# A change to a kernel

A Trainium2 kernel in Tile. Each change is traced through the code before it is run; then its result is given, and at the end why.

## The reference

~~~python
import numpy as np
import jax
import jax.numpy as jnp
def _softmax(x, axis=-1):
    return jax.nn.softmax(x, axis=axis)
def _gelu(x):
    return jax.nn.gelu(x, approximate=True)
def _silu(x):
    return jax.nn.silu(x)
def _sigmoid(x):
    return jax.nn.sigmoid(x)
def _layernorm(x, axis=-1, eps=1e-5):
    m = jnp.mean(x, axis=axis, keepdims=True)
    v = jnp.var(x, axis=axis, keepdims=True)
    return (x - m) / jnp.sqrt(v + eps)
def _scatter_add(tgt, idx, src, axis=0):
    return tgt.at[idx].add(src)
def _segment_sum(src, seg, n):
    return jax.ops.segment_sum(src, seg, n)
kernel_name = 'mk_adj_preln_d2_adj_512_f6270d'
def setup_inputs(seed: int = 0):
    np.random.seed(seed)
    _w = jnp.asarray
    def _rec_inputs():
        import jax
        import jax.numpy as jnp
        _gk = jax.random.key(seed)
        x = -0.0002928 + 1 * jax.random.normal(jax.random.fold_in(_gk, 1), (4096, 512), jnp.float32)
        _a = jax.random.bernoulli(jax.random.fold_in(_gk, 2), 0.00390625, (4096, 4096))
        _a = jnp.logical_or(_a, jnp.swapaxes(_a, -1, -2))
        _a = jnp.logical_or(_a, jnp.eye(4096, dtype=bool))
        _af = _a.astype(jnp.float32)
        _af = _af * jax.random.uniform(jax.random.fold_in(_gk, 3), (4096, 4096), jnp.float32, 0.05, 1)
        adj = _af
        return x, adj
    x, adj = _rec_inputs()
    def _L0_gnn_setup():
        import jax, jax.numpy as jnp
        import numpy as np
        N = 8192
        DIN = 512
        DOUT = 512
        key = jax.random.key(seed)
        k1, k2, k3 = jax.random.split(key, 3)
        x = jax.random.normal(k1, (N, DIN), dtype=jnp.float32)
        adj = jax.random.uniform(k2, (N, N), dtype=jnp.float32)
        W = jax.random.normal(k3, (DIN, DOUT), dtype=jnp.float32) * (1.0 / np.sqrt(DIN))
        b = jnp.zeros((DOUT,), dtype=jnp.float32)
        return {'x': x, 'adj': adj, 'W': W, 'b': b}
    _L0_gnn_all = _L0_gnn_setup()
    _L0_gnn_in = {k: v for k, v in _L0_gnn_all.items() if k in ('W', 'b', )}
    del _L0_gnn_all
    def _L1_gnn_setup():
        import jax, jax.numpy as jnp
        import numpy as np
        ALPHA = 0.2
        NEG_INF = -1000000000000.0
        key = jax.random.key(seed)
        k1, k2, k3, k4, k5 = jax.random.split(key, 5)
        N, F = (4096, 512)
        inp = jax.random.normal(k1, (N, F), dtype=jnp.float32)
        adj = jax.random.randint(k2, (N, N), 0, 2).astype(jnp.float32)
        W = jax.random.normal(k3, (F, F), dtype=jnp.float32) * (1.414 / np.sqrt(F))
        a = jax.random.normal(k4, (2 * F, 1), dtype=jnp.float32) * 0.05
        wtrans = jax.random.normal(k5, (2 * F, F), dtype=jnp.float32) * (1.414 / np.sqrt(1.5 * F))
        return {'inp': inp, 'adj': adj, 'W': W, 'a': a, 'wtrans': wtrans}
    _L1_gnn_all = _L1_gnn_setup()
    _L1_gnn_in = {k: v for k, v in _L1_gnn_all.items() if k in ('W', 'a', 'wtrans', )}
    del _L1_gnn_all
    return {
        "x": x,
        "adj": adj,
        "L0_gnn_W": _L0_gnn_in["W"],
        "L0_gnn_b": _L0_gnn_in["b"],
        "L1_gnn_W": _L1_gnn_in["W"],
        "L1_gnn_a": _L1_gnn_in["a"],
        "L1_gnn_wtrans": _L1_gnn_in["wtrans"],
    }
def reference(x, adj, L0_gnn_W, L0_gnn_b, L1_gnn_W, L1_gnn_a, L1_gnn_wtrans):
    import jax
    import jax.numpy as jnp
    def _L0_gnn_ref(x, adj, W, b):
        import jax, jax.numpy as jnp
        import numpy as np
        N = 8192
        DIN = 512
        DOUT = 512
        rowsum = adj.sum(axis=1)
        d_inv_sqrt = jnp.where(rowsum > 0, rowsum ** (-0.5), 0.0)
        normalized_adj = d_inv_sqrt[:, None] * adj * d_inv_sqrt[None, :]
        support = normalized_adj @ x
        out = support @ W + b
        return jax.nn.relu(out)
    def _L1_gnn_ref(inp, adj, W, a, wtrans):
        import jax, jax.numpy as jnp
        import numpy as np
        ALPHA = 0.2
        NEG_INF = -1000000000000.0
        F_out = W.shape[1]
        h = inp @ W
        Wh1 = h @ a[:F_out, :]
        Wh2 = h @ a[F_out:, :]
        e = jax.nn.leaky_relu(Wh1 + Wh2.T, ALPHA)
        mask = adj > 0
        attention = jax.nn.softmax(jnp.where(mask, e, NEG_INF), axis=1)
        negative_attention = -jax.nn.softmax(jnp.where(mask, -e, NEG_INF), axis=1)
        h_prime = attention @ inp
        h_prime_negative = negative_attention @ inp
        h_prime_double = jnp.concatenate([h_prime, h_prime_negative], axis=1)
        new_h_prime = h_prime_double @ wtrans
        return jax.nn.elu(new_h_prime)
    h = jnp.maximum(_layernorm(x, axis=-1), 0.0)
    x = x + _L0_gnn_ref(h, adj, L0_gnn_W, L0_gnn_b)
    h = jnp.maximum(_layernorm(x, axis=-1), 0.0)
    x = x + _L1_gnn_ref(h, adj, L1_gnn_W, L1_gnn_a, L1_gnn_wtrans)
    return x
~~~

## The kernel

This version passes the check below. Parts that the changes do not touch are left out, as marked.

~~~python
from contextlib import ExitStack
from functools import partial
import concourse.bass as bass
import concourse.tile as tile
from concourse import bass_isa, mybir
from concourse._compat import with_exitstack
F32 = mybir.dt.float32
U8 = mybir.dt.uint8
U16 = mybir.dt.uint16
I32 = mybir.dt.int32
BF16 = mybir.dt.bfloat16
AF = mybir.ActivationFunctionType
ALU = mybir.AluOpType
AX = mybir.AxisListType
PSUM = bass.MemoryType.PSUM
DRAM = bass.MemoryType.DRAM
P = 128
IB = 512
GROUPS = ((28, 4), (16, 4), (26, 2), (20, 4), (0, 4), (4, 4), (8, 4), (12, 4), (24, 2))
EARLY = {(24, 2): (3,)}
PAIR0 = 16
Y_PARTS = (8, 11, 13)
T_PARTS = (7, 9)
EPS = 1e-5
# ... lines 25 to 35 stand in the diff
MAXS = 40.0
TINY = 2.0**-110
def dense_layer1(
    tc, adj_t, wtrans, out, x1_dram, table, s_all, t_all, ident, ones, load_adj_t, bank
):
    nc = tc.nc
    N, F = out.shape
    NJ, NB, NT, FC = N // P, N // IB, IB // P, F // P
    NP = NJ // 2
    QJ, QR = NJ // NE, N // NE + 1
    nm = {}
    run_max = {}
    with tc.tile_pool(name="inp", bufs=1) as inp_pool, tc.tile_pool(
        name="nm_even", bufs=1
    ) as nm_even, tc.tile_pool(name="nm_odd", bufs=1) as nm_odd, tc.tile_pool(
        name="ain1", bufs=2
    ) as ain, tc.tile_pool(name="mrow", bufs=1) as mrow, tc.tile_pool(
        name="q", bufs=2
    ) as qpool, tc.tile_pool(name="wt", bufs=1) as wt_pool, tc.tile_pool(
        name="rows", bufs=1
    ) as rows, tc.tile_pool(name="tmp", bufs=1) as tmp, tc.tile_pool(
        name="p", bufs=3
    ) as p_pool, tc.tile_pool(name="u", bufs=1) as u_pool, tc.tile_pool(
        name="work1", bufs=1
    ) as work, tc.tile_pool(name="small1", bufs=2) as small:
# ... lines 61 to 65 left out
        for j in range(NJ):
            h = inp_pool.tile([P, F], F32, tag=f"inp{j}", name=f"inp{j}")
            row = j // QJ * QR + j % QJ * P
# ... lines 69 to 88 left out
        row = {}
        def max_unit(b, jp):
            at = load_adj_t(ain, b, jp)
# ... lines 92 to 94 left out
        def make_rows(b):
# ... lines 96 to 105 left out
            top = [tile_of(tmp, f"top{g}") for g in range(2)]
# ... lines 107 to 187 left out
        for jp in range(NP):
# ... lines 189 to 241 left out
):
    nc = tc.nc
    N, F = x.shape
    NJ = N // P
    NP = NJ // 2
    FC = F // P
    RC = N // 4
    NR = N // RB
    NH = NR // 4
    EN = N // NE
    EJ = NJ // NE
    ER = EN + 1
    NC = sum(CHUNKS)
    FIRST = CHUNKS[0] * P
    MID = (CHUNKS[0] + CHUNKS[1]) * P
    LEN = NC * P
    STR = LEN + 2 * P
    RPT = NR // NTAB
# ... lines 260 to 266 stand in the diff
    dram = ctx.enter_context(tc.tile_pool(name="dram", bufs=1, space=DRAM))
    def bank(name):
        return ps.tile([P, 512], F32, tag="ps", name=name)
    ones = const.tile([P, P], F32, name="ones")
    nc.vector.memset(ones, 1.0)
    ident = const.tile([P, P], F32, name="ident")
    with sbuf(name="init", bufs=1) as init:
# ... lines 274 to 276 left out
        while n < P:
            nc.vector.tensor_scalar(column[:, n : 2 * n], column[:, :n], float(n), None, ALU.add)
            n *= 2
        line = bank("line")
        nc.tensor.matmul(line[:, :P], column[0:1, :], ones[0:1, :], start=True, stop=True)
        nc.vector.tensor_tensor(ident, column, line[:, :P], ALU.is_equal)
    ident16 = const.tile([P, P], BF16, name="ident16")
    nc.gpsimd.tensor_copy(ident16, ident)
    d_all = const.tile([P, NJ], F32, name="d_all")
    s_all = const.tile([P, NJ], F32, name="s_all")
    t_all = const.tile([P, NJ], F32, name="t_all")
    base = const.tile([P, 1], F32, name="base")
    nc.vector.tensor_copy(base, line[:, 0:1])
    eighth = const.tile([P, 1], F32, name="eighth")
    nc.vector.memset(eighth, 0.0)
    for e in range(1, NE):
        step = const.tile([P, 1], F32, tag="step", name=f"step{e}")
        nc.vector.tensor_scalar(step, base, e * NH - 0.5, None, ALU.is_gt)
# ... lines 295 to 306 stand in the diff
        dram.tile([NE * ER, ROW], I32, tag=f"table{g}", name=f"table{g}") for g in range(NTAB)
    ]
    s_dram = dram.tile([N], F32, tag="sd", name="sd")
    wa_dram = dram.tile([2, F], F32, tag="wad", name="wad")
    lst_dram = [dram.tile([NH * STR, 1], I32, tag=f"ld{g}", name=f"ld{g}") for g in range(2)]
    def rows_of(g, e):
        return table[g][e * ER : e * ER + EN, :].rearrange("(k p) c -> p k c", p=P)
    def load_adj_t(pool, b, jp):
        at = pool.tile([P, 2, IB], F32, tag="ain", name=f"at{b}_{jp}")
        nc.sync.dma_start(
            out=at,
            in_=adj_t[jp * 2 * P : (jp + 1) * 2 * P, b * IB : (b + 1) * IB].rearrange(
                "(c p) i -> p c i", p=P
# ... lines 320 to 326 stand in the diff
    def window(n):
# ... lines 328 to 350 stand in the diff
        return nc.gpsimd.indirect_dma_start(
            out=lst_dram[g][:, :],
            out_offset=bass.IndirectOffsetOnAxis(ap=off[g][:, e, c : c + 1], axis=0),
            in_=li[e * NH : (e + 1) * NH, :],
            in_offset=None,
        )
    def deal(g):
        src = lst_dram[g].rearrange("(b n) o -> b (n o)", n=STR)
        k = 0
        for n in CHUNKS:
            i = nc.gpsimd.dma_start(
                out=idx[g][:, :, k : k + n],
                in_=src[:, k * P : (k + n) * P].rearrange("b (p k) -> p b k", k=n),
            )
            k += n
        return i
    def mean_var(pool, xt, name, pin):
        st = pool.tile([P, 6], F32, tag="st", name=f"st{name}")
        i = nc.vector.bn_stats(st, xt)
        if pin:
            tc.keep_in_program_order(i)
        mv = pool.tile([P, 2], F32, tag="mv", name=f"mv{name}")
        nc.vector.bn_aggr(mv, st)
        return mv
    others = [g for g in range(NTAB) if g != tab0]
    def put_row(queue, g, j, h):
        return queue.dma_start(
            out=rows_of(g, j // EJ)[:, j % EJ, :ROW_W], in_=h.bitcast(I32)
        )
# ... lines 380 to 386 stand in the diff
                out_offset=None,
                in_=table[2 * n // RPT],
                in_offset=bass.IndirectOffsetOnAxis(
                    ap=idx[n // NH][:, n % NH, c + k : c + k + 1], axis=0
                ),
            )
            if between:
                tc.keep_in_program_order(i)
    def scores(s, z, t):
        n = z.shape[1]
        return nc.vector.tensor_tensor(
            z, t.to_broadcast([P, n, RB]), s.unsqueeze(1).to_broadcast([P, n, RB]), ALU.add
        )
    def exps(z, p, bound=False, pin=False):
# ... lines 401 to 415 stand in the diff
        while half > 2:
            n = half // 2
            nc.vector.tensor_tensor(t[:, :n], t[:, :n], t[:, half - n : half], ALU.add)
            half -= n
        total = pool.tile([P, 2 * RB], F32, tag="total", name=f"total{r}", bufs=bufs)
        nc.vector.tensor_tensor(total, t[:, 0], t[:, 1], ALU.add)
        return total
    def inverse_sums(pool, r, total):
        cs = bank(f"cs{r}")
        nc.tensor.matmul(cs[:, 0:1], total, ones[:, 0:1], start=True, stop=True)
        rl = pool.tile([P, 1], F32, tag="rl", name=f"rl{r}")
        nc.vector.reciprocal(rl, cs[:, 0:1])
# ... lines 428 to 448 stand in the diff
                rank,
                [[-1, EN]],
                base=EN,
                channel_multiplier=0,
                allow_small_or_imprecise_dtypes=True,
            )
            before = pool.tile([P, NE + 1, NH], F32, name="before")
            nc.gpsimd.memset(before[:, 0, :], 0.0)
            for e in range(NE):
                nc.vector.tensor_tensor(
                    before[:, e + 1, :], before[:, e, :], ident[:, e * NH : (e + 1) * NH], ALU.add
                )
            start = pool.tile([NH, 1], F32, name="start")
            nc.gpsimd.iota(
                start,
                [[0, 1]],
                base=0,
                channel_multiplier=STR,
                allow_small_or_imprecise_dtypes=True,
# ... lines 468 to 474 stand in the diff
        for k in (2, 1, 0):
# ... lines 476 to 528 stand in the diff
            nc.gpsimd.partition_broadcast(b_bc, b_row)
        def load_weights(ln_pool):
            a_sb = small.tile([P, 2 * FC], F32, tag="a_sb", name="a_sb", bufs=1)
            tc.keep_in_program_order(nc.scalar.dma_start(out=a_sb, in_=a_cols))
            w1t = []
            for c in range(FC):
                w1t.append(ln_pool.tile([P, F], F32, tag="w1t", name=f"w1t{c}", bufs=FC))
                tc.keep_in_program_order(
# ... lines 537 to 539 left out
        def weight_rows(ln_pool, a_sb, w1t):
            wp = bank("wa_ps")
            for c in range(FC):
# ... lines 543 to 545 left out
            row = ln_pool.tile([2, F], F32, tag="wa_row", name="wa_row", bufs=1)
# ... lines 547 to 550 left out
        def normalize(out, xt, name, pin=False):
# ... lines 552 to 563 left out
        def turn_x(ln_pool, j, pin=False):
            hx = ln_pool.tile([P, F], F32, tag="hx", name=f"hx{j}", bufs=2)
            normalize(hx, xs.pop(j), f"a{j}", pin)
            tp = bank(f"tx{j}")
# ... lines 568 to 583 left out
        def sum_adj(j, pin):
            part = parts[j] = small.tile([P, 4], F32, tag="part", name=f"part{j}")
# ... lines 586 to 603 left out
        def scale(yp, j):
# ... lines 605 to 616 left out
            nc.scalar.activation(y0[j], yp, AF.Copy, scale=d)
        def pack(pool, i0, j0, at, pin=False):
            nj, w = at.shape[1:]
            e, k = j0 // EJ, j0 % EJ
            late = late0 // EJ == e and i0 // TT == tab0
            if late:
                masks[i0] = late_m
            elif k == 0:
                masks[i0] = pool.tile([P, EJ, w], U8, tag="m", name=f"m{i0}_{j0}")
            m = masks[i0][:, k : k + nj]
            if pool is bits_pool:
                nc.scalar.activation(m, at, AF.Sign)
            else:
                i = nc.vector.tensor_scalar(m, at, 0.0, None, ALU.is_gt)
# ... lines 631 to 637 stand in the diff
                    c = late0 % EJ + n_late if late else 0
                    nc.gpsimd.dma_start(
                        out=rows_of(t, e)[
                            :, c:, ROW_W + (a - t * TT) * P // 4 : ROW_W + (b - t * TT) * P // 4
                        ],
                        in_=masks[i0][:, c:, (a - i0) * P : (b - i0) * P].bitcast(I32),
# ... lines 644 to 651 stand in the diff
        def mark():
            while marking:
                tc.keep_in_program_order(marking.pop(0)())
        def load_xr(j):
            xrs[j] = xin.tile([P, F], F32, tag="xr", name=f"xr{j}")
            nc.sync.dma_start(out=xrs[j], in_=x[j * P : (j + 1) * P, :])
        def affine(y, acc, j):
            nc.vector.scalar_tensor_tensor(y, acc, d_all[:, j : j + 1], b_bc, ALU.mult, ALU.add)
# ... lines 660 to 662 left out
        def evict(i0, acc, work, _):
            return {
                i0 + k: affine(new_y(work, i0 + k), a, i0 + k) for k, a in enumerate(acc)
# ... lines 666 to 718 left out
        def spread_s(i0, n):
            rows = bank(f"s_ps{i0}")
            nc.tensor.matmul(rows[:n, :P], s_all[:, i0 : i0 + n], ident, start=True, stop=True)
            row = small.tile([6, P], F32, tag="s_row", name=f"s_row{i0}", bufs=1)
# ... lines 723 to 726 left out
        def load_at(pool, i0, n, j0, nj):
            at = pool.tile([P, nj, n * P], F32, tag="at", name=f"at{i0}_{j0}")
# ... lines 729 to 735 left out
        def multiply(acc, j, at, between=None):
# ... lines 737 to 742 left out
        H = F // 2
# ... lines 744 to 765 left out
        def multiply_blocks(acc, n, jp, at, t):
# ... lines 767 to 784 left out
            for x in range(n // 2):
                p16, p23, p45, _ = acc[x]
                product(x, p16[:, :H], a[:, q, 0, 0], ya[:, :H], True)
                product(x, p16[:, H:], t[:, 1, q], s[:, 0], False)
                product(x, p45[:, :H], a[:, q, 1, 1], s[:, 2], True)
                product(x, p45[:, H:], t[:, 0, q], ya[:, H:], False)
                product(x, p23[:, :H], a[:, q, 1, 0], yb[:, :H], True)
                product(x, p23[:, H:], t[:, 3, q], yb[:, H:], False)
                if not last:
                    seventh(x)
        i0, n = GROUPS[0]
        with sbuf(name="w0", bufs=1) as w0_pool, sbuf(name="ain", bufs=9) as ain, sbuf(name="xs", bufs=5) as x_pool, sbuf(name="at6", bufs=5) as at_pool, sbuf(name="bits6", bufs=3) as bits6, sbuf(name="ln", bufs=3) as ln_pool:
            dummy = ain.tile([P, RC], F32, tag="ain", name="dummy")
            dummy = dummy[:, : NH * STR // P].bitcast(I32)
            nc.gpsimd.memset(dummy, EN)
            for g in range(2):
                nc.gpsimd.dma_start(
                    out=lst_dram[g].rearrange("(p n) o -> p (n o)", p=P), in_=dummy
                )
            zero = ain.tile([P, RC], F32, tag="ain", name="zero")
            zero = zero[:, :ROW].bitcast(I32)
            nc.gpsimd.memset(zero, 0)
            for g in range(NTAB):
                nc.gpsimd.dma_start(
                    out=table[g].rearrange("(e r) c -> e r c", r=ER)[:, EN, :], in_=zero[:NE]
                )
            nc.gpsimd.dma_start(
                out=rows_of(tab0, late0 // EJ)[:, late0 % EJ : late0 % EJ + n_late, :],
                in_=zero.unsqueeze(1).to_broadcast([P, n_late, ROW]),
            )
            w0_sb = w0_pool.tile([P, FC, F], F32, name="w0_sb")
# ... lines 816 to 835 left out
            for j in range(NJ):
# ... lines 837 to 846 left out
                if j == NJ - 8:
                    vectors = load_weights(ln_pool)
                if j == NJ - 2:
                    weight_rows(ln_pool, *vectors)
                turn = partial(turn_x, ln_pool, j + 3, j < 2) if j < NJ - 3 else None
                multiply(acc, j, ats[j], turn)
                if j + 1 < NJ:
                    scale(yps.pop(j + 1), j + 1)
                pack(bits6, i0, j, ats.pop(j), j < 2)
                mark()
        pending = (GROUPS[0], partial(evict, i0, acc))
# ... lines 858 to 874 stand in the diff
            ok = small.tile([P, 8], F32, tag="ok", name="ok", bufs=1)
            nc.gpsimd.memset(ok, 1.0)
            nc.vector.tensor_tensor(listed, listed, count, ALU.is_equal)
            for g in range(2):
                nc.vector.tensor_reduce(ok[:, 4 + g : 5 + g], listed[:, g], AX.X, ALU.min)
            nc.vector.tensor_tensor(room[0], room[0], room[1], ALU.min)
            nc.vector.tensor_scalar(ok[:NH, 0:1], room[0], 0.0, None, ALU.is_ge)
            nc.vector.tensor_reduce(ok[:, 1:2], d_all, AX.X, ALU.min)
            nc.vector.tensor_scalar(ok[:, 1:2], ok[:, 1:2], 0.0, None, ALU.is_gt)
            for g, vec in enumerate((s_all, t_all)):
                sq = small.tile([P, NJ], F32, tag="sq", name=f"sq{g}", bufs=1)
                nc.vector.tensor_tensor(sq, vec, vec, ALU.mult)
                nc.vector.tensor_reduce(ok[:, 2 + g : 3 + g], sq, AX.X, ALU.max)
# ... lines 888 to 898 left out
        def group(b, work, at_pool, sum_pool, step, prod, n_h=2):
            nonlocal pending
            i0, n = GROUPS[b]
# ... lines 902 to 947 left out
        t_pool = rest.enter_context(sbuf(name="t", bufs=1))
        t_tiles = {}
        for k in (1, 0):
            t_tiles[k] = t_pool.tile([P, T_PARTS[k], 3, H], F32, tag=f"t{k}", name=f"t{k}")
        xin = rest.enter_context(sbuf(name="xin", bufs=2))
        make_pool = lists.enter_context(sbuf(name="make", bufs=1))
        with sbuf(name="work0", bufs=2) as work, sbuf(name="sums", bufs=3) as sum_pool, sbuf(name="at", bufs=6) as at_pool:
            def prod(name):
                return work.tile([P, F], F32, tag="q", name=name, bufs=1)
            for b in range(1, len(GROUPS) - 1):
                def step(jp):
                    if jp == 2 and b == 4:
                        make_lists(1)
# ... lines 961 to 968 stand in the diff
            while joining:
                joining.pop(0)()
        lists.close()
        late = lates.enter_context(sbuf(name="late", bufs=1, side="right"))
        late_h = late.tile([P, n_late, ROW_W], F32, name="late_h")
        ut0 = late.tile([P, 2, FC, P], F32, name="ut0")
        s_pair = late.tile([P, P], F32, name="s_pair")
        with sbuf(name="work2", bufs=2) as work, sbuf(name="sums2", bufs=2) as sum_pool, sbuf(name="at2", bufs=4) as at_pool, sbuf(name="scratch", bufs=1) as scratch, sbuf(name="pair", bufs=1) as pair:
            gts, ps0, totals, u0 = {}, {}, {}, {}
            blocks = (2 * PAIR0 + 1, 2 * PAIR0)
            n_block = CHUNKS[0] + CHUNKS[1]
            def row_tile(name):
                return bits_pool.tile([P, 4 * F], U8, tag="m", name=name).bitcast(F32)
            def gather0(a):
                if a < 2:
                    k = 1 - a
                    gt = y_pool.tile([P, Y_PARTS[k] * F], F32, tag=f"y{k}", name=f"g0_{a}")
                else:
                    gt = t_pool.tile([P, T_PARTS[0] * 3 * H], F32, tag="t0", name=f"g0_{a}")
                gt = gt[:, : CHUNKS[a] * ROW].bitcast(I32)
                gts[a] = gt.rearrange("p (k c) -> p k c", c=ROW)
                gather(gts[a], PAIR0, a)
            def parts0(r):
                a = r % 2
                return (gts[a], 0, CHUNKS[a]), (gts[a + 1], CHUNKS[a], CHUNKS[a + 1])
            def s_of0(r):
                return s_pair[:, r % 2 * RB : (r % 2 + 1) * RB]
# ... lines 996 to 1008 stand in the diff
                z = row_tile(f"zl{r}")[:, : n_late * RB].rearrange("p (k c) -> p k c", c=RB)
                tc.keep_in_program_order(
                    scores(s_of0(r), z, late_h[:, :, ROW_T : ROW_T + 1])
                )
                exps(z, p, bound=True)
# ... lines 1014 to 1044 stand in the diff
                turn_u(r, u, ut0)
            def step(jp):
                if jp == 0:
                    nc.scalar.dma_start(
                        out=s_pair,
# ... lines 1050 to 1079 left out
    def sparse_layer1():
        nonlocal make_pool, rank, before, start, verdict
        with ExitStack() as pools:
# ... lines 1083 to 1086 left out
            tmp, small, p_pool = pool("tmp", 1), pool("small1", 2), pool("p", 3)
# ... lines 1088 to 1091 left out
            gath, wgt, us, uts, srow = {}, {}, {}, {PAIR0: ut0}, {}
# ... lines 1093 to 1098 left out
            def join_next():
                if joining:
                    tc.keep_in_program_order(joining.pop(0)())
            def gather1(n, a):
                k = pairs.index(n)
                gt = g_pools[k % 2, a].tile([P, CHUNKS[a], ROW], I32, tag="g", name=f"g{a}_{n}")
                gather(gt, n, a, join_next if 3 < current < 30 else None)
                gath.setdefault(n, []).append(gt)
            def parts(r):
                t = gath[r // 2][r % 2 : r % 2 + 2]
                return (t[0], 0, t[0].shape[1]), (t[1], t[0].shape[1], t[1].shape[1])
# ... lines 1110 to 1116 stand in the diff
                    if r in first:
                        exps(z[:, k : k + n], p[:, k : k + n], pin=True)
                        mask_out(r, p[:, k : k + n], gt[:, :, ROW_W:].bitcast(U8))
                if r not in first:
# ... lines 1121 to 1141 stand in the diff
            def turn(r):
                if r % 2 == 0:
                    uts[r // 2] = ut_pool.tile([P, 2, FC, P], F32, tag="ut", name=f"ut{r // 2}")
                turn_u(r, us.pop(r), uts[r // 2])
            def finish1(j):
                ut = uts.pop(j)
                x1 = work.tile([P, F], F32, tag="x1", name=f"x1_{j}")
                nc.sync.dma_start(out=x1, in_=x1_dram[j])
                po = bank(f"o1_{j}")
                for g in range(2):
                    for c in range(FC):
# ... lines 1153 to 1187 left out
            for k, r in enumerate(order):
# ... lines 1189 to 1205 left out
                if k == 3:
                    lates.close()
                    make_pool = pool("make1", 1)
                    rank, before, start = list_tables(make_pool)
# ... lines 1210 to 1234 left out
def kernel(x, adj, L0_gnn_W, L0_gnn_b, L1_gnn_W, L1_gnn_a, L1_gnn_wtrans):
# ... lines 1236 to 1251 left out
    args = [
        nc.dram_tensor(k, v.shape, mybir.dt.from_np(v.dtype), kind="ExternalInput").ap()
        for k, v in arrays.items()
    ]
    args.append(nc.dram_tensor("out", (n, f), F32, kind="ExternalOutput").ap())
# ... lines 1257 to 1260 left out
~~~

## The check

Each version is built for the chip and then run in the instruction-level simulator with its race detector on. The run must end, and the outputs must be finite and agree with the reference within bounds. A version can fail by a data race, a semaphore race, a deadlock, NaN or inf, wrong values, a read of memory that it has not written, or a refusal by the build. The simulator fills memory that was never written with NaN and refuses most reads of bytes that still belong to an earlier tile. Tile gives a tile its slot at its first write; tiles of one tag take their slots in the order in which the code first writes them, while other ready work may be reordered; a deadlock over slots is found when the kernel is built. The race detector takes semaphore waits and drains, with what follows from them, as order. Queue order serves between TensorE's matmuls and transposes, except in the row-tile case below; on another engine it does not order a compute instruction's write after an earlier compute instruction's read, whatever the distance. It also counts as data races, when nothing orders them, two engines on one PSUM bank and 32-partition quadrant, reads included; two matmuls from different row tiles of one tiling mode into one bank and quadrant; and two Pool instructions in which different Q7 cores both read or both write the same 16 partitions, the cores being counted from each operand's start partition. A wait on an engine's compute instruction covers its earlier compute instructions. Most reads of SBUF or PSUM bytes last written under another tensor's name are refused, padding included.

## Change 1, to the kernel above

~~~diff
--- before.py
+++ after.py
@@ -25,11 +25,18 @@
 ALPHA = 0.2
 NEG = -1e12
 RB = 64
+SB = 32
 NE = 8
-CAPS = (168, 144, 168)
-SHARES = (0.24, 0.163, 0.24)
+CODES = (1, 3, 2, 16, 8, 12, 4)
+CAPS = (88, 40, 88, 152, 88, 40, 88)
+SHARES = (0.104, 0.0297, 0.104, 0.16, 0.104, 0.0297, 0.104)
 NTAB = 8
 CHUNKS = (8, 6, 8)
+ENDS = (5, 3)
+HALVES = (
+    ((0, 1, 2, 3, 4, 8, 9, 10, 11, 12, 13), tuple(range(3, 14))),
+    ((0, 1, 2, 3, 4, 5, 9, 10, 11, 12, 13), tuple(range(11))),
+)
 ROW_T = 512
 ROW_W = 516
 ROW = 644
@@ -260,7 +267,8 @@
     TT = RPT * RB // P
     late0, n_late = GROUPS[-1]
     tab0 = PAIR0 // TT
-    LOFF = (0, CAPS[0], CAPS[0] + CAPS[1])
+    NK = len(CAPS)
+    OUTER, INNER = ENDS[0] * P, ENDS[1] * P
     sbuf = partial(tc.tile_pool, reuse_waits="tile")
     const = ctx.enter_context(sbuf(name="const", bufs=1))
     ps = ctx.enter_context(tc.tile_pool(name="ps", bufs=8, space=PSUM))
@@ -295,12 +303,12 @@
         nc.vector.tensor_tensor(eighth, eighth, step, ALU.add)
     nc.vector.tensor_scalar(base, eighth, float(ER), float(EN), ALU.mult, ALU.add)
     sign = const.tile([P, 1], F32, name="sign")
-    nc.gpsimd.memset(sign[:RB, :], 1.0)
-    nc.gpsimd.memset(sign[RB:, :], -1.0)
-    off = [const.tile([NH, NE, 3], I32, name=f"off{g}") for g in range(2)]
+    for k in range(P // SB):
+        nc.gpsimd.memset(sign[k * SB : (k + 1) * SB, :], (1.0, -1.0)[k % 2])
+    off = [const.tile([NH, NE, NK], I32, name=f"off{g}") for g in range(2)]
     idx = [const.tile([P, NH, NC], I32, name=f"idx{g}") for g in range(2)]
-    count = const.tile([P, 2, 3], F32, name="count")
-    listed = const.tile([P, 2, 3], F32, name="listed")
+    count = const.tile([P, 2, NK], F32, name="count")
+    listed = const.tile([P, 2, NK], F32, name="listed")
     room = [const.tile([NH, 1], F32, name=f"room{g}") for g in range(2)]
     x1_dram = [dram.tile([P, F], F32, tag=f"x1d{j}", name=f"x1d{j}") for j in range(NJ)]
     table = [
@@ -320,7 +328,7 @@
             ),
         )
         return at
-    steps = [(c, r) for c in range(3) for r in range(CAPS[c] // 8)]
+    steps = [(c, r) for c in range(NK) for r in range(CAPS[c] // 8)]
     def place(c, n, side):
         p = SHARES[c]
         return (n + side * 8 * (n * (1 - p)) ** 0.5) / p
@@ -328,23 +336,29 @@
         c, r = steps[n]
         lo = max(8 * r, int(place(c, 8 * r, -1)) // 8 * 8) if r else 0
         return min(lo, EN - 64), min(EN, int(place(c, 8 * r + 8, 1)) // 8 * 8 + 8)
-    def list_round(keys, lst, n):
+    def list_round(g, n):
         c, r = steps[n]
+        if r == 0:
+            keys[g] = make_pool.tile([P, EN], F32, tag="key", name=f"key{g}_{c}")
+            lst[g] = make_pool.tile([P, max(CAPS)], F32, tag="lst", name=f"lst{g}_{c}", bufs=2)
+            nc.vector.scalar_tensor_tensor(
+                keys[g], codes[g], float(CODES[c]), rank, ALU.is_equal, ALU.mult
+            )
         lo, hi = window(n)
-        top = lst[:, LOFF[c] + 8 * r : LOFF[c] + 8 * r + 8]
-        nc.vector.max(top, keys[:, c, lo:hi])
+        key, top = keys[g][:, lo:hi], lst[g][:, 8 * r : 8 * r + 8]
+        nc.vector.max(top, key)
         if r + 1 < CAPS[c] // 8:
-            nc.vector.match_replace(keys[:, c, lo:hi], top, keys[:, c, lo:hi], 0.0)
+            nc.vector.match_replace(key, top, key, 0.0)
     def count_listed(g, c, lst):
         one = make_pool.tile([P, EN], F32, tag="flag16", name=f"listed{g}_{c}")[:, : CAPS[c]]
         nc.vector.tensor_scalar(
-            one, lst[:, LOFF[c] : LOFF[c] + CAPS[c]], 0.0, None, ALU.is_gt
+            one, lst[:, : CAPS[c]], 0.0, None, ALU.is_gt
         )
         nc.vector.tensor_reduce(listed[:, g, c : c + 1], one, AX.X, ALU.add)
     def table_rows(g, c, lst):
-        li = make_pool.tile([P, CAPS[c]], I32, tag=f"li{c}", name=f"li{g}_{c}")
-        src = lst[:, LOFF[c] : LOFF[c] + CAPS[c]]
-        nc.vector.tensor_scalar(li, src, -1.0, base, ALU.mult, ALU.add)
+        li = make_pool.tile([P, max(CAPS)], I32, tag="li", name=f"li{g}_{c}", bufs=2)
+        li = li[:, : CAPS[c]]
+        nc.vector.tensor_scalar(li, lst[:, : CAPS[c]], -1.0, base, ALU.mult, ALU.add)
         return li
     def join(g, li, n):
         c, e = n // NE, n % NE
@@ -380,7 +394,7 @@
     def gather(gt, n, a, between=None):
         c = sum(CHUNKS[:a])
         for k in range(CHUNKS[a]):
-            if between and k % 4 == 2:
+            if between and k % 3 == 1:
                 between()
             i = nc.gpsimd.indirect_dma_start(
                 out=gt[:, k, :],
@@ -401,15 +415,29 @@
         nc.vector.scalar_tensor_tensor(z, z, ALPHA, z, ALU.mult, ALU.max)
         if bound:
             nc.vector.tensor_scalar(z, z, 2 * MAXS, -2 * MAXS, ALU.min, ALU.max)
+        z = z.rearrange("p k (h i) -> p k h i", h=2)
         for g in range(2):
-            i = nc.scalar.activation(p[:, :, g, :], z, AF.Exp, scale=(1.0, -1.0)[g])
+            i = nc.scalar.activation(p[:, :, :, g], z, AF.Exp, scale=(1.0, -1.0)[g])
             if pin:
                 tc.keep_in_program_order(i)
     def mask_out(r, p, mask):
         m = mask[:, :, r % RPT * RB : (r % RPT + 1) * RB]
+        m = m.rearrange("p k (h i) -> p k h i", h=2)
         for g in range(2):
-            e = p[:, :, g, :]
+            e = p[:, :, :, g]
             nc.vector.scalar_tensor_tensor(e, m, 0.0, e, ALU.is_gt, ALU.mult)
+    def half_products(r, u, p, row, chunks, end=True, pin=False):
+        for ks in zip(*chunks):
+            for h, k in enumerate(ks):
+                i = nc.tensor.matmul(
+                    u[h * RB : (h + 1) * RB],
+                    p[:, k, h].rearrange("p g i -> p (g i)"),
+                    row(k),
+                    start=k == HALVES[r % 2][h][0],
+                    stop=end and k == chunks[h][-1],
+                )
+                if pin:
+                    tc.keep_in_program_order(i)
     def tree(pool, r, q, half, tag="tree", bufs=3):
         t = pool.tile([P, half, 2 * RB], F32, tag=tag, name=f"tree{r}", bufs=1)
         nc.vector.tensor_tensor(t, q[:, :half], q[:, half : 2 * half], ALU.add)
@@ -428,21 +456,22 @@
         nc.vector.tensor_tensor(rl, rl, sign, ALU.mult)
         return rl
     def turn_u(r, u, ut):
-        tp = ps.tile([P, FC, 2, RB], F32, tag="ps", name=f"tp{r}")
+        tp = ps.tile([P, FC, 2, 2, SB], F32, tag="ps", name=f"tp{r}")
         for c in range(FC):
             nc.tensor.transpose(
-                tp[:, c].rearrange("p g i -> p (g i)"), u[:, c * P : (c + 1) * P], ident
+                tp[:, c].rearrange("p h g i -> p (h g i)"), u[:, c * P : (c + 1) * P], ident
             )
         for g in range(2):
-            nc.scalar.copy(ut[:, g, :, (r % 2) * RB : (r % 2 + 1) * RB], tp[:, :, g, :])
+            half = ut[:, g, :, (r % 2) * RB : (r % 2 + 1) * RB]
+            nc.scalar.copy(half.rearrange("p c (h i) -> p c h i", h=2), tp[:, :, :, g, :])
     flag_pools, lates = (ctx.enter_context(ExitStack()) for _ in range(2))
     flag_pool = flag_pools.enter_context(sbuf(name="flags", bufs=1, side="right"))
-    flags = [flag_pool.tile([P, EJ * NE, 2 * NH], BF16, name="flags0")]
+    flags = [flag_pool.tile([P, EJ * NE, 4 * NH], BF16, name="flags0")]
     late_mask = lates.enter_context(sbuf(name="late_mask", bufs=1, side="right"))
     late_m = late_mask.tile([P, EJ, TT * P], U8, name="late_m")
     with sbuf(name="y0", bufs=1) as y_pool, sbuf(name="wa", bufs=1) as wa_pool, sbuf(name="bits", bufs=4) as bits_pool, sbuf(name="small0", bufs=4) as small, ExitStack() as rest, ExitStack() as lists:
         list_pool = lists.enter_context(sbuf(name="list", bufs=1, side="right"))
-        flags.append(list_pool.tile([P, EJ * NE, 2 * NH], BF16, name="flags1"))
+        flags.append(list_pool.tile([P, EJ * NE, 4 * NH], BF16, name="flags1"))
         def list_tables(pool):
             rank = pool.tile([P, EN], F32, name="rank")
             nc.gpsimd.iota(
@@ -468,7 +497,7 @@
             )
             return rank, before, start
         rank, before, start = list_tables(list_pool)
-        keys, lst = {}, {}
+        codes, keys, lst = {}, {}, {}
         b_bc = wa_pool.tile([P, F], F32, name="b_bc")
         wa_bc = [wa_pool.tile([P, F], F32, tag=f"wa{g}", name=f"wa{g}") for g in range(2)]
         y_tiles = {}
@@ -476,53 +505,68 @@
             y_tiles[k] = y_pool.tile([P, Y_PARTS[k] * F], F32, tag=f"y{k}", name=f"y{k}")
         xs, hx_t, ars, parts, y0, xrs = {}, {}, {}, {}, {}, {}
         masks, marking = {}, []
-        def make_keys(g):
-            bits = make_pool.tile([P, 2, EJ * NE, NH], BF16, tag="flag16", name=f"flag16_{g}")
-            kp = ps.tile([P, 2, EN], BF16, tag="ps", name=f"kp{g}")
-            for a in range(2):
-                nc.vector.tensor_scalar(bits[:, a], flags[g][:, :, a::2], 0.0, None, ALU.is_gt)
+        def block_codes(g, b):
+            bits = make_pool.tile([P, 2, EJ * NE, NH], BF16, tag="flag16", name=f"flag16_{g}_{b}")
+            kp = ps.tile([P, 2, EN], BF16, tag="ps", name=f"kp{g}_{b}")
+            for h in range(2):
+                nc.vector.tensor_scalar(bits[:, h], flags[g][:, :, 2 * b + h :: 4], 0.0, None, ALU.is_gt)
                 for k in range(EJ):
                     nc.tensor.transpose(
-                        kp[:, a, k * P : (k + 1) * P],
-                        bits[:, a, k * NE : (k + 1) * NE].rearrange("p e b -> p (e b)"),
+                        kp[:, h, k * P : (k + 1) * P],
+                        bits[:, h, k * NE : (k + 1) * NE].rearrange("p e b -> p (e b)"),
                         ident16,
                     )
-            keys[g] = make_pool.tile([P, 3, EN], F32, tag="keys", name=f"keys{g}")
-            lst[g] = make_pool.tile([P, sum(CAPS)], F32, tag="lst", name=f"lst{g}")
-            key, cnt = keys[g], count[:, g]
-            for a in range(2):
-                nc.vector.tensor_tensor(key[:, 2 * a], kp[:, a], rank, ALU.mult)
-            nc.vector.tensor_tensor(key[:, 1], key[:, 0], kp[:, 1], ALU.mult)
-            for a in range(2):
-                nc.vector.tensor_tensor(key[:, 2 * a], key[:, 2 * a], key[:, 1], ALU.subtract)
-            one = make_pool.tile([P, EN], F32, tag="flag16", name=f"one{g}")
-            for c in range(3):
-                nc.vector.tensor_scalar(one, key[:, c], 0.0, None, ALU.is_gt)
-                nc.vector.tensor_reduce(cnt[:, c : c + 1], one, AX.X, ALU.add)
+            if b == 0:
+                codes[g] = code = make_pool.tile([P, EN], F32, tag="code", name=f"code{g}")
+            else:
+                keys[g] = code = make_pool.tile([P, EN], F32, tag="key", name=f"code_b{g}")
+            nc.vector.tensor_copy(code, kp[:, 0])
+            nc.vector.scalar_tensor_tensor(code, kp[:, 1], 2.0, code, ALU.mult, ALU.add)
+        def join_codes(g):
+            both = make_pool.tile([P, EN], F32, tag="flag16", name=f"both{g}")
+            op, code = nc.vector.tensor_tensor, codes[g]
+            op(both, code, keys[g], ALU.min)
+            nc.vector.tensor_scalar(both, both, 0.0, 16.0, ALU.is_gt, ALU.mult)
+            nc.vector.scalar_tensor_tensor(code, keys[g], 4.0, code, ALU.mult, ALU.add)
+            op(code, code, both, ALU.max)
+        def count_nodes(g, kinds):
+            one = make_pool.tile([P, EN], F32, tag="flag16", name=f"one{g}_{kinds[0]}")
+            for c in kinds:
+                nc.vector.tensor_scalar(one, codes[g], float(CODES[c]), None, ALU.is_equal)
+                nc.vector.tensor_reduce(count[:, g, c : c + 1], one, AX.X, ALU.add)
         def make_places(g):
-            cnt = count[:, g]
-            o_ps = ps.tile([NH, NE + 1, 4], F32, tag="ps", name=f"o_ps{g}")
+            o_ps = ps.tile([NH, NE + 1, NK + 1], F32, tag="ps", name=f"o_ps{g}")
             for e in range(NE + 1):
-                nc.tensor.matmul(o_ps[:, e, 0:3], before[:, e, :], cnt, start=True, stop=True)
-            o = make_pool.tile([NH, NE, 3], F32, tag="o", name=f"o{g}")
-            tot = make_pool.tile([NH, 4], F32, tag="tot", name=f"tot{g}")
-            nc.vector.tensor_copy(tot[:, 0:3], o_ps[:, NE, 0:3])
-            begin = make_pool.tile([NH, 3], F32, tag="begin", name=f"begin{g}")
-            nc.vector.memset(begin[:, 0:1], 0.0)
-            nc.vector.tensor_scalar(begin[:, 1:2], tot[:, 0:1], float(FIRST), None, ALU.max)
-            nc.vector.tensor_scalar(
-                begin[:, 2:3], tot[:, 2:3], -1.0, float(LEN), ALU.mult, ALU.add
-            )
-            nc.vector.tensor_scalar(begin[:, 2:3], begin[:, 2:3], 0.0, None, ALU.max)
-            for c in range(3):
-                nc.vector.tensor_scalar(
-                    o[:, :, c], o_ps[:, 0:NE, c], begin[:, c : c + 1], float(LEN), ALU.add, ALU.min
-                )
-            nc.vector.tensor_scalar(off[g], o, start, None, ALU.add)
-            end = tot[:, 3:4]
-            nc.vector.tensor_scalar(end, begin[:, 2:3], float(MID), None, ALU.min)
-            nc.vector.tensor_tensor(end, end, begin[:, 1:2], ALU.subtract)
-            nc.vector.tensor_tensor(room[g], end, tot[:, 1:2], ALU.subtract)
+                nc.tensor.matmul(
+                    o_ps[:, e, 0:NK], before[:, e, :], count[:, g], start=True, stop=True
+                )
+            o = make_pool.tile([NH, NE, NK], F32, tag="o", name=f"o{g}")
+            tot = make_pool.tile([NH, NK], F32, tag="tot", name=f"tot{g}")
+            nc.vector.tensor_copy(tot, o_ps[:, NE, 0:NK])
+            begin = make_pool.tile([NH, NK], F32, tag="begin", name=f"begin{g}")
+            free = make_pool.tile([NH, 4], F32, tag="free", name=f"free{g}")
+            op, one = nc.vector.tensor_tensor, nc.vector.tensor_scalar
+            def at(t, c):
+                return t[:, c : c + 1]
+            nc.vector.memset(at(begin, 0), 0.0)
+            one(at(begin, 1), at(tot, 0), float(INNER), None, ALU.max)
+            op(at(begin, 2), at(begin, 1), at(tot, 1), ALU.add)
+            op(at(begin, 3), at(begin, 2), at(tot, 2), ALU.add)
+            one(at(begin, 3), at(begin, 3), float(FIRST), None, ALU.max)
+            one(at(begin, 6), at(tot, 6), -1.0, float(LEN), ALU.mult, ALU.add)
+            one(at(begin, 5), at(begin, 6), float(LEN - INNER), None, ALU.min)
+            op(at(begin, 5), at(begin, 5), at(tot, 5), ALU.subtract)
+            op(at(begin, 4), at(begin, 5), at(tot, 4), ALU.subtract)
+            one(at(free, 0), at(begin, 2), -1.0, float(OUTER), ALU.mult, ALU.add)
+            one(at(free, 1), at(begin, 5), float(OUTER - LEN), None, ALU.add)
+            one(at(free, 2), at(begin, 4), float(MID), None, ALU.min)
+            op(at(free, 2), at(free, 2), at(begin, 3), ALU.subtract)
+            op(at(free, 2), at(free, 2), at(tot, 3), ALU.subtract)
+            nc.vector.tensor_reduce(room[g], free[:, 0:3], AX.X, ALU.min)
+            one(begin[:, 4:], begin[:, 4:], 0.0, None, ALU.max)
+            for c in range(NK):
+                one(o[:, :, c], o_ps[:, 0:NE, c], at(begin, c), float(LEN), ALU.add, ALU.min)
+            one(off[g], o, start, None, ALU.add)
         def load_bias(ln_pool):
             b_row = ln_pool.tile([1, F], F32, tag="b_row", name="b_row", bufs=1)
             nc.scalar.dma_start(out=b_row, in_=b0)
@@ -631,7 +675,7 @@
                 if pin:
                     tc.keep_in_program_order(i)
             m = masks[i0]
-            half, r = i0 // (NJ // 2), i0 % (NJ // 2) * 2
+            half, r = i0 // (NJ // 2), i0 % (NJ // 2) * 4
             if k + nj == EJ:
                 for t in range(i0 // TT, (i0 + w // P - 1) // TT + 1):
                     a, b = max(i0, t * TT), min(i0 + w // P, (t + 1) * TT)
@@ -644,8 +688,8 @@
                     )
                 marking.append(partial(
                     nc.vector.tensor_reduce,
-                    flags[half].rearrange("p (k e) b -> p k e b", e=NE)[:, :, e, r : r + w // RB],
-                    m.bitcast(I32).rearrange("p c (b w) -> p c b w", w=RB // 4),
+                    flags[half].rearrange("p (k e) b -> p k e b", e=NE)[:, :, e, r : r + w // SB],
+                    m.bitcast(I32).rearrange("p c (b w) -> p c b w", w=SB // 4),
                     AX.X,
                     ALU.max,
                 ))
@@ -858,17 +902,18 @@
         listing, joining = [], []
         verdict = None
         def make_lists(g):
-            make_keys(g)
             def rows_and_joins(c):
                 count_listed(g, c, lst[g])
                 li = table_rows(g, c, lst[g])
                 joining.extend(partial(join, g, li, m) for m in range(c * NE, (c + 1) * NE))
-                if c == 2:
+                if c == NK - 1:
                     joining.append(partial(deal, g))
+            listing.extend(partial(block_codes, g, b) for b in range(2))
+            listing.append(partial(join_codes, g))
+            listing.extend(partial(count_nodes, g, k) for k in ((0, 1), (2, 3), (4, 5), (6,)))
+            listing.append(partial(make_places, g))
             for n, (c, r) in enumerate(steps):
-                listing.append(partial(list_round, keys[g], lst[g], n))
-                if n == 5:
-                    listing.append(partial(make_places, g))
+                listing.append(partial(list_round, g, n))
                 if r + 1 == CAPS[c] // 8:
                     listing.append(partial(rows_and_joins, c))
         def judge(small):
@@ -961,8 +1006,9 @@
                     for _ in range(2 if jp != 2 else 0):
                         if listing:
                             listing.pop(0)()
-                    if joining:
-                        joining.pop(0)()
+                    for _ in range(1 + jp % 2):
+                        if joining:
+                            joining.pop(0)()
                 group(b, work, at_pool, sum_pool, step, prod)
             while listing:
                 listing.pop(0)()
@@ -996,13 +1042,19 @@
             def weights0(r):
                 nk = sum(CHUNKS[r % 2 : r % 2 + 2])
                 z = scratch.tile([P, nk, RB], F32, tag="z", name=f"z{r}")
-                p = ps0[r] = pair.tile([P, nk + n_late, 2, RB], F32, name=f"p{r}")
+                n = nk + n_late
+                if r == blocks[0]:
+                    p = pair.tile([P, n, 2, 2, SB], F32, name=f"p{r}")
+                else:
+                    p = t_pool.tile([P, T_PARTS[1] * 3 * H], F32, tag="t1", name=f"p{r}")
+                    p = p[:, : n * 2 * RB].rearrange("p (k h g i) -> p k h g i", h=2, g=2, i=SB)
+                ps0[r] = p
                 for gt, k, n in parts0(r):
                     scores(s_of0(r), z[:, k : k + n], gt[:, :, ROW_T : ROW_T + 1].bitcast(F32))
                 exps(z, p[:, :nk], bound=True, pin=True)
                 for gt, k, n in parts0(r):
                     mask_out(r, p[:, k : k + n], gt[:, :, ROW_W:].bitcast(U8))
-                q = p[:, :nk].rearrange("p k g c -> p k (g c)")
+                q = p[:, :nk].rearrange("p k h g i -> p k (h g i)")
                 totals[r] = tree(scratch, r, q, nk // 2, "z", 2)
             def late_weights0(r):
                 p, total = ps0[r][:, n_block : n_block + n_late], totals[r]
@@ -1014,31 +1066,19 @@
                 k = late0 % EJ
                 mask_out(r, p, late_m[:, k : k + n_late])
                 for k in range(n_late):
-                    q = p[:, k].rearrange("p g c -> p (g c)")
+                    q = p[:, k].rearrange("p h g i -> p (h g i)")
                     nc.vector.tensor_tensor(total, total, q, ALU.add)
-            def product0(r, lo=0, hi=n_block):
-                if lo == 0:
-                    u0[r] = bank(f"u{r}")
-                for gt, k0, n in parts0(r):
-                    for k in range(max(lo - k0, 0), min(hi - k0, n)):
-                        i = nc.tensor.matmul(
-                            u0[r],
-                            ps0[r][:, k0 + k].rearrange("p g c -> p (g c)"),
-                            gt[:, k, :F].bitcast(F32),
-                            start=k0 + k == 0,
-                            stop=False,
-                        )
-                        if r == blocks[0]:
-                            tc.keep_in_program_order(i)
+            def product0(r):
+                u0[r] = bank(f"u{r}")
+                def row(k):
+                    gt, k0, n = parts0(r)[k >= parts0(r)[1][1]]
+                    return gt[:, k - k0, :F].bitcast(F32)
+                half_products(r, u0[r], ps0[r], row, HALVES[r % 2], False, r == blocks[0])
             def late_product0(r):
-                for k in range(n_late):
-                    nc.tensor.matmul(
-                        u0[r],
-                        ps0[r][:, n_block + k].rearrange("p g c -> p (g c)"),
-                        late_h[:, k, :F],
-                        start=False,
-                        stop=k == n_late - 1,
-                    )
+                def row(k):
+                    return late_h[:, k - n_block, :F]
+                late = range(n_block, n_block + n_late)
+                half_products(r, u0[r], ps0[r], row, (late, late))
                 rl = inverse_sums(scratch, r, totals[r])
                 u = xin.tile([P, F], F32, tag="xr", name=f"us{r}")
                 nc.scalar.activation(u, u0[r], AF.Copy, scale=rl)
@@ -1110,7 +1150,7 @@
             def weights(r):
                 nk = sum(CHUNKS[r % 2 : r % 2 + 2])
                 z = tmp.tile([P, nk, RB], F32, tag="z", name=f"z{r}", bufs=1)
-                p = p_pool.tile([P, nk, 2, RB], F32, tag="p", name=f"p{r}")
+                p = p_pool.tile([P, nk, 2, 2, SB], F32, tag="p", name=f"p{r}")
                 s = srow[r // 8][:, r % 8 * RB : (r % 8 + 1) * RB]
                 for gt, k, n in parts(r):
                     scores(s, z[:, k : k + n], gt[:, :, ROW_T : ROW_T + 1].bitcast(F32))
@@ -1121,21 +1161,15 @@
                     exps(z, p)
                     for gt, k, n in parts(r):
                         mask_out(r, p[:, k : k + n], gt[:, :, ROW_W:].bitcast(U8))
-                wgt[r] = (p, tree(small, r, p.rearrange("p k g c -> p k (g c)"), nk // 2))
+                wgt[r] = (p, tree(small, r, p.rearrange("p k h g i -> p k (h g i)"), nk // 2))
             def product(r):
                 p, total = wgt.pop(r)
                 rl = None if r in first else inverse_sums(small, r, total)
                 u = bank(f"u{r}")
-                nk = p.shape[1]
-                for gt, k0, n in parts(r):
-                    for k in range(n):
-                        nc.tensor.matmul(
-                            u,
-                            p[:, k0 + k].rearrange("p g c -> p (g c)"),
-                            gt[:, k, :F].bitcast(F32),
-                            start=k0 + k == 0,
-                            stop=k0 + k == nk - 1,
-                        )
+                def row(k):
+                    gt, k0, n = parts(r)[k >= parts(r)[1][1]]
+                    return gt[:, k - k0, :F].bitcast(F32)
+                half_products(r, u, p, row, HALVES[r % 2])
                 rl = rl or inverse_sums(small, r, total)
                 us[r] = work.tile([P, F], F32, tag="us", name=f"us{r}")
                 nc.scalar.activation(us[r], u, AF.Copy, scale=rl)
~~~

### Trace

1. The hunks in order.
 - Constants: SB=32, seven CODES/CAPS/SHARES, ENDS=(5, 3), HALVES. CHUNKS stays (8, 6, 8).
 - NK=7, OUTER=640, INNER=384.
 - `sign` alternates per 32 partitions. `off`, `count` and `listed` grow to NK.
 - `list_round` builds one `key` and one `lst` per kind. `li` has one tag, bufs=2.
 - `gather` calls `between` at k % 3 == 1.
 - `exps` and `mask_out` use layout (k h g i). `half_products` is new.
 - `turn_u` uses (h g i). `flags` widen to 4*NH.
 - `make_keys` becomes `block_codes`, `join_codes` and `count_nodes`. `make_places` handles seven kinds.
 - `pack` reduces per SB columns. `make_lists` queues all stages.
 - The step loop issues one or two joins per trip.
 - `weights0`, `product0`, `late_product0`, `weights` and `product` use the new layout, one p in tag `t1`.

2. Layout of p. The columns of `p[:, k]` run h*64 + g*32 + i. The scale is 1 for g=0 and -1 for g=1. `sign` sets partitions 0-31 to 1, 32-63 to -1, 64-95 to 1, 96-127 to -1, which is g under that order. `total` is flattened as (h g i), so the sums matmul puts the same order on partitions. `turn_u` reads `tp[:, :, :, g, :]` into column h*32+i of the half. These agree.

3. PSUM in `half_products`. The outputs are `u[0:64]` and `u[64:128]`, with K=128 and M=64, so they are two column tiles over the same rows. For r even, h=0 starts at k=0 and h=1 at k=3. Could the second start clear the first sum? The Trainium skill's PSUM page gives the clear as bank times the quadrants written: 0-63 for h=0, 64-127 for h=1. They are disjoint, and no two row tiles are involved. Both tuples have 11 entries, so `zip` drops none. The stops fall on 13 and 13 for r even, 13 and 10 for r odd. In `late_product0`, k is 14 and 15 and never equals a start index, so it accumulates.

4. New storage in `weights0`. With n = 14 + 2 = 16, p needs 16*128 = 2048 floats. Tag `t1` holds 9*3*256 = 6912 floats. `exps` writes k 0..13 before `mask_out`, the tree or the matmul reads them; the late two are written by `late_weights0` before its product. The loop variable n is overwritten only after its use. Nothing unwritten is read here.

5. Codes. `flags[g][:, :, 2*b+h::4]` picks the 32-column half h of block b of each pair. `kp` is [P, 2, 512] bf16, 2048 bytes, one bank. Per block the code is h0 + 2*h1; joined it is a + 4*b, and 16 where both are nonzero, since max(15, 16) = 16. So CODES mean: 1 only a/h0, 3 a both, 2 only a/h1, 16 both blocks, 8 b/h1, 12 b both, 4 b/h0. Each operation has at most one PSUM tensor input, as the skill requires of VectorE.

6. Places. SHARES over 4096 nodes give about 426, 122, 426, 655 and mirrored ends. begin0 = 0; begin1 = max(426, 384) = 426; begin2 = 548; begin3 = max(974, 1024) = 1024. `free` is 640 - 548 = 92 at the front, about the same at the rear, and 1792 - 1024 - 655 = 113 in the middle. So `room` is typically positive, and each cap is well above its mean (53 of 88, 15 of 40, 82 of 152). The printed tests of `ok` therefore favour the sparse path over the dense fallback on this input.

7. Slots of `li` with bufs=2: could a third write precede the joins of the first? In the printed step loop, kind 0's eight joins take about 5 or 6 trips at 1.5 per trip, while the next two kinds take 18 listing entries, 9 trips. The first slot is free before the third write. The listing queue holds 73 + 7 + 8 = 88 entries, 44 trips; from b == 4, four groups of 16 trips remain. The half with g=0 runs in `sparse_layer1`, whose pacing lines are left out; no verdict is drawn there.

8. The skipped columns. For r even, `HALVES[0][0]` leaves out k = 5, 6, 7, so sub-half h=0 must have no neighbour in those columns of the first chunk. `make_places` provides that list positions 0..547 hold kinds 0 and 1 and are below OUTER = 640. The question is which column k a list position lands in.

9. `join` scatters `li` contiguously at `off`, so position q of a block sits at DRAM row block*STR + q. `deal` is untouched by the diff and reads `src[:, k * P : (k + n) * P].rearrange("b (p k) -> p b k", k=n)`. With n = 8 the inner index is k: q = p*8 + k. Position 0 goes to (p 0, k 0), position 5 to (p 0, k 5), position 426 to (p 53, k 2), position 1023 to (p 127, k 7). Column k holds the positions with q % 8 == k, not positions k*128..k*128+127.

10. `gather` then takes `idx[..., c + k]` into `gt[:, k, :]`, and the product uses `row(k)` with `p[:, k, h]`, so nothing rearranges the columns back. Position 5 is of kind 0, a neighbour of h=0 alone, at k = 5, which `HALVES[0][0]` skips. About 3/8 of kinds 0 and 1, some 205 of the roughly 1200 listed nodes that h=0 may use, never enter its sum.

11. The other cases. For r even, h=1 skips k = 0, 1, 2 and loses 3/8 of kinds 1 and 2. For r odd the parts are chunks 1 and 2; h=0 skips k = 6, 7, 8, which are columns 0, 1, 2 of the last chunk, and h=1 skips 11, 12, 13, which are columns 5, 6, 7. The last chunk also has n = 8 with (p k), so code 4, 12 and 8 nodes are lost there too. Previously all 14 columns were multiplied, so the dealing order did not matter.

12. Does anything make the loss cancel? `tree` sums p over all 14 columns, so the denominator counts the missing nodes while the numerator does not. `listed` equals `count`, because the lists themselves are complete, and `room` does not test columns. Thus `ok` does not notice. The values are finite: each reciprocal still has positive sums.

13. Weighing. Banks, layout, codes and storage close on printed lines. The mismatch between `deal` and HALVES acts on every pair taken by the sparse path, dropping sizeable weights from both attention sums in every row block, with finite results and no ordering fault. The remaining uncertainty is the left-out list pacing in the sparse phase and the exact bounds of the comparison. The forecast is wrong values.

Verdict before the run: it gives wrong values (chance of passing: 5 in 100).

### Result

The version gave wrong values.

~~~text
output 0 (4096, 512): relative error 1.352e-01 (under 2e-2 is asked for); farthest at (1315, 34): 2.091679811477661 for 3.722562313079834
~~~

## Trying a fix

Steps 9 to 11 found it: `deal` interleaves positions over eight columns while `HALVES` skips three. The lost weights fit output 0's relative error of 1.352e-01 against 2e-2, and 2.0917 for 3.7226 at (1315, 34). The dealing must respect the bounds in `ENDS`.

~~~diff
--- before.py
+++ after.py
@@ -372,5 +372,6 @@
         src = lst_dram[g].rearrange("(b n) o -> b (n o)", n=STR)
         k = 0
-        for n in CHUNKS:
+        head = (ENDS[1], ENDS[0] - ENDS[1], CHUNKS[0] - ENDS[0])
+        for n in (*head, CHUNKS[1], *head[::-1]):
             i = nc.gpsimd.dma_start(
                 out=idx[g][:, :, k : k + n],
~~~

Dealing by 3, 2, 3, 6, 3, 2, 3 columns puts positions below 640 in columns 0 to 4 and those from 384 on in columns 3 and up, mirrored at the rear. Each DMA keeps its 2048 runs and all 22 columns are filled. Four more DMAs per half, of which only the last is pinned, slightly shift the Pool order; a second numerical fault could be hidden, but the other index arithmetic closes. Chance of passing: 89 in 100.

The patched version passed the check.

The run confirms that dealing by 3, 2, 3, 6, 3, 2, 3 columns cures the fault in the simulator; the patched version was not run on a chip. No column skip is given up. The forecast's "of which only the last is pinned" does not hold: the printed step loop calls `joining.pop(0)()` unpinned. Lists that overrun `room` were not shown to be tested.

## Why change 1 failed

The rule comes from the code: `make_places` starts kind 1 at 384 or later and `room`, which `judge` tests, requires it to end by 640, with the mirror image at the rear, so a skipped column may hold none of the positions that its half needs. Before the change `for k in range(n)` multiplied every column, in any order. The rule rests on the code's own indexing, so a chip would compute the same wrong sums (not run).

The trace in hindsight. The forecast of wrong values was right. Steps 8 to 10 decided it and hold. Recounted: 204 of the 548 front positions have q % 8 in 5..7, close to "some 205"; kinds 0, 1 and 3 total 1203. Step 6's estimate that the sparse path is taken is supported by the failing result. Step 7 leaves the half with g=0 open, because its pacing in `sparse_layer1` is in left-out lines. The failing run reports no ordering or storage fault, and the patched version showed no second fault.

To carry over. When a product is cut to chosen columns of a gathered list, work out which list positions the unchanged index load puts in each column; a dealing order that was free while all columns were summed becomes a requirement.
